# Gated cross-attention with rotary keys, then a quantised feed-forward output

A Trainium2 kernel in raw Bass, and a series of changes to it. Each change is traced through the code, then its result is given.

`projections` takes 4 chunks of 512 latent tokens and 8 chunks of 512 context tokens: Vector normalises a chunk, the Tensor engine transposes it into `turn_ps`, Scalar's `affine` moves it to `tok`, and it is split into high and low parts. `split_product` then sums three high/low products per output tile in `proj_ps`; for a context chunk, four K quads and four V tiles alternate, save that the last chunk takes K's quad 3 before V's tile 2. Scalar copies each sum out, Vector rotates K into `k_rot` and `k_hi`, GpSimd subtracts to make `k_lo`, and Sync stores everything to scratch tensors in DRAM. `attention` then runs 16 head pairs of 16 key steps over that scratch, and `output` applies the output projection and the quantised feed-forward. Counting semaphores order the hand-overs between engines within a block, and slots are chosen by the parity or remainder of a running count.

## The inputs

The reference program's inputs, by name, type and shape:

~~~text
x: float32 [2, 1024, 512]
ctx_1024: float32 [2, 2048, 512]
g_xattn: float32 [1]
g_ffn: float32 [1]
L0_xattn_cos: float32 [2048, 32]
L0_xattn_sin: float32 [2048, 32]
L0_xattn_ln_lat_g: float32 [512]
L0_xattn_ln_lat_b: float32 [512]
L0_xattn_ln_ctx_g: float32 [512]
L0_xattn_ln_ctx_b: float32 [512]
L0_xattn_Wq: float32 [512, 1024]
L0_xattn_Wkv: float32 [512, 2048]
L0_xattn_Wo: float32 [1024, 512]
L0_xattn_bo: float32 [512]
L0_ffn_rhs: float32 [512, 512]
~~~

## The kernel

This version passes the check below. Parts that the changes do not touch are left out, as marked.

~~~python
from contextlib import ExitStack
import concourse.bass as bass
from concourse import mybir
F32 = mybir.dt.float32
F32R = mybir.dt.float32r
BF16 = mybir.dt.bfloat16
ALU = mybir.AluOpType
ACT = mybir.ActivationFunctionType
AX = mybir.AxisListType
P = 128
BATCH = 2
NQ = 1024
NS = 2048
DIM = 512
HEADS = 16
DHEAD = 64
HALF = DHEAD // 2
INNER = HEADS * DHEAD
KT = DIM // P
CH = 512
CT = CH // P
QCH = BATCH * NQ // CH
CCH = BATCH * NS // CH
QUADS = HEADS // 4
PAIRS = HEADS // 2
ALLPAIRS = BATCH * PAIRS
STEPS = NS // P
OT = INNER // P
EPS = 1e-5
SCALE = DHEAD**-0.5
CLIP_LOW = 1.670170079024566e-05
CLIP_HIGH = 59874.14171519782
INT8_MAX = 127.0
ROUND = 12582912.0
# ... lines 35 to 49 left out
):
    q_scr = nc.dram_tensor("q_scr", (BATCH, INNER, 2, NQ), F32, kind="Internal").ap()
    k_scr = nc.dram_tensor("k_scr", (BATCH, QUADS, 4, 4, HALF, NS), F32, kind="Internal").ap()
    v_scr = nc.dram_tensor("v_scr", (BATCH * NS, INNER), F32, kind="Internal").ap()
    sum_scr = nc.dram_tensor("sum_scr", (ALLPAIRS, 2, NQ), F32, kind="Internal").ap()
    rec_scr = nc.dram_tensor("rec_scr", (ALLPAIRS, 2, NQ), F32, kind="Internal").ap()
    o_scr = nc.dram_tensor("o_scr", (BATCH, INNER, NQ), F32, kind="Internal").ap()
    with ExitStack() as ctx:
# ... lines 58 to 72 left out
        kqv_in = [sem(f"kqv_in{i}") for i in range(2)]
        def load_pair(sp, slot, b, quad, j, pair):
            for a in range(2):
                sp.dma_start(k_st[slot][:, a, :].bitcast(F32), k_scr[b, quad, j + a, :, :, :]).then_inc(kqv_in[slot], 16)
                for twice in range(2):
                    sp.dma_start(q_st[slot][twice * DHEAD:(twice + 1) * DHEAD, a, :, :].bitcast(F32),
                                 q_scr[b, bass.ds(pair * P + a * DHEAD, DHEAD), :, :]).then_inc(kqv_in[slot], 16)
            sp.dma_start(v_st[slot][:, :, :],
                         v_scr[bass.ds(b * NS, NS), bass.ds(pair * P, P)].rearrange("(t p) d -> p t d", p=P)
                         ).then_inc(kqv_in[slot], 16)
# ... lines 83 to 120 left out
    def __init__(self, late, sum_scr, rec_scr, o_scr):
        self.late, self.sum_scr, self.rec_scr, self.o_scr = late, sum_scr, rec_scr, o_scr
# ... lines 123 to 136 left out
    def store_output(self, sp, n, b, pair):
        late = self.late
        sp.wait_ge(late.o_made, n + 1)
        sp.dma_start(self.o_scr[b, bass.ds(pair * P, P), :], late.o_out[:, :]).then_inc(late.o_stored, 16)
    def reciprocals(self, dve, n):
        late = self.late
        dve.wait_ge(late.sum_in, 16 * (n + 1))
        if not isinstance(n, int) or n >= 1:
            dve.wait_ge(late.rec_stored, 16 * n)
        dve.reciprocal(late.rec_sq[:, :, :], late.sum_sq[:, :, :]).then_inc(late.rec_made, 1)
    def normalise(self, pool, n):
        late = self.late
        pool.wait_ge(late.rec_in, 32 * (n + 1))
        pool.wait_ge(late.o_copied, n + 1)
        if not isinstance(n, int) or n >= 1:
            pool.wait_ge(late.o_stored, 16 * n)
        pool.tensor_tensor(late.o_out[:, :], late.o_raw[:, :], late.recip[:, :], ALU.mult
                           ).then_inc(late.o_made, 1)
def tools(nc, ctx):
    def sb(name, shape, dt=F32):
        return ctx.enter_context(nc.sbuf_tensor(name, shape, dt))
    def ps(name, shape, dt=F32):
        return ctx.enter_context(nc.psum_tensor(name, shape, dt))
    def sem(name):
        return ctx.enter_context(nc.semaphore(name))
    return sb, ps, sem
def split_product(pe, acc, stationary, moving, waits=((), (), ())):
    terms = [(s, m) for a, b in ((0, 0), (1, 0), (0, 1))
             for s, m in zip(stationary[a], moving[b], strict=True)]
    for n, (s, m) in enumerate(terms):
        if n % KT == 0:
            for sem, value in waits[n // KT]:
                pe.wait_ge(sem, value)
        last = pe.matmul(acc, s, m, start=(n == 0), stop=(n == len(terms) - 1))
    return last
def projections(nc, ctx, x, context, cos_t, sin_t, affines, wq, wkv, q_scr, k_scr, v_scr,
                ident, ident_bf, ones, eps_col, g_xattn, g_ffn, gates, gate_tanh, w_stage, raw, tok, load_pair):
    sb, ps, sem = tools(nc, ctx)
    WST = 2
# ... lines 176 to 187 left out
    QSLOT = 4
    with ExitStack() as latents_only:
# ... lines 190 to 193 left out
        q_lo = lsb("q_lo", [P, QSLOT, CH], F32R)
    v_out = sb("v_out", [P, CT, INNER])
    k_raw = sb("k_raw", [P, 2, 2, CH])
    k_cos = sb("k_cos", [P, 2, CH])
    k_sin = sb("k_sin", [P, 2, CH])
    k_rot = sb("k_rot", [P, 2, 2, CH])
    k_hi = sb("k_hi", [P, 2, 2, CH], F32R)
    k_lo = sb("k_lo", [P, 2, 2, CH], F32R)
    proj_ps = ps("proj_ps", [P, 4, CH])
    turn_ps = ps("turn_ps", [P, KT, CH])
    consts_set = sem("consts_set")
    ident_set = sem("ident_set")
# ... lines 206 to 223 left out
    front_normed = sem("front_normed")
    CHUNK = (slice(0, CT), moments_made, meanvar_made, std_made, rstd_made, normed)
    FRONT = (slice(0, CT // 2), front_moments_made, front_meanvar_made, front_std_made, front_rstd_made, front_normed)
    BACK = (slice(CT // 2, CT),) + CHUNK[1:]
    turned = sem("turned")
    affine_made = sem("affine_made")
    tok_hi_made = sem("tok_hi_made")
    tok_lo_made = sem("tok_lo_made")
    q_summed = sem("q_summed")
    q_hi_made = sem("q_hi_made")
    q_lo_made = sem("q_lo_made")
    q_stored = [sem(f"q_stored{i}") for i in range(QSLOT)]
    v_summed = sem("v_summed")
    v_copied = sem("v_copied")
    v_stored = [sem(f"v_stored{i}") for i in range(CT)]
    k_summed = sem("k_summed")
    k_copied = sem("k_copied")
    k_turning = sem("k_turning")
    k_rotated = sem("k_rotated")
    k_hi_made = sem("k_hi_made")
    k_lo_made = sem("k_lo_made")
    k_stored = [sem(f"k_stored{i}") for i in range(2)]
    MT = INNER // P
    IN_TURN = [(what, j) for j in range(QUADS) for what in "kv"]
    K_AHEAD = IN_TURN[:5] + [("k", 3), ("v", 2), ("v", 3)]
    def last_pass(n):
        return 2 * n + 1 if isinstance(n, int) and n < QCH else n + QCH
    def passes(n):
        return (2 * n, 2 * n + 1) if n < QCH else (n + QCH,)
    def slot_read(eng, n):
        if isinstance(n, int) and n < 2:
            return
        if isinstance(n, int) and n < QCH + 2:
            eng.wait_ge(q_summed, MT * (n - 1))
        else:
            eng.wait_ge(k_summed, QUADS * (n - QCH - 1))
    block = ctx.enter_context(nc.Block())
    @block.sync
    def _(sp):
        def load_chunk(n, slot, src):
            if not isinstance(n, int) or n >= 2:
                sp.wait_ge(turned, KT * (n - 1))
            sp.dma_start(raw[:, slot, :, :], src.rearrange("(t p) d -> p t d", p=P)).then_inc(raw_in[slot], 16)
        def load_rope(c, slot, s0):
            if not isinstance(c, int) or c >= 2:
                sp.wait_ge(k_rotated, 2 * QUADS * (c - 1))
            for f, table in enumerate((cos_t, sin_t)):
                for j in range(4):
                    sp.dma_start(rope[j * HALF:(j + 1) * HALF, slot, f, :],
                                 table[:, bass.ds(s0, CH)]).then_inc(rope_in[slot], 16)
        def load_stage(w):
            s = w % WST
            if w >= WST:
                sp.wait_ge(w_hi_made, w - WST + 1)
                if w - WST < 2:
                    sp.wait_ge(w_lo_made, w - WST + 1)
                else:
                    sp.wait_ge(wkv_lo_made, w - WST - 1)
            if w < 2:
                for k in range(2):
                    row = (2 * w + k) * P
                    sp.dma_start(w_stage[:, s, k * INNER:(k + 1) * INNER], wq[row:row + P, :]).then_inc(stage_in[s], 16)
            else:
                row = (w - 2) * P
                for k in range(2):
                    sp.dma_start(w_stage[:, s, k * INNER:(k + 1) * INNER],
                                 wkv[row:row + P, k * INNER:(k + 1) * INNER]).then_inc(stage_in[s], 16)
        def store_q(n, m):
            g = MT * n + m
            s = g % QSLOT
            b, c0 = n * CH // NQ, n * CH % NQ
            for part, made, t in ((0, q_hi_made, q_hi), (1, q_lo_made, q_lo)):
                sp.wait_ge(made, g + 1)
                sp.dma_start(q_scr[b, m * P:(m + 1) * P, part, c0:c0 + CH],
                             t[:, s, :].bitcast(F32)).then_inc(q_stored[s], 16)
        def chunk_rows(n):
            return x[n * CH:(n + 1) * CH, :] if n < QCH else context[(n - QCH) * CH:(n - QCH + 1) * CH, :]
        sp.dma_start(gates[:, 0:1], g_xattn.broadcast_to((P, 1))).then_inc(gates_in, 16)
        sp.dma_start(gates[:, 1:2], g_ffn.broadcast_to((P, 1))).then_inc(gates_in, 16)
# ... lines 303 to 306 left out
        sp.dma_start(gains[:, :, :], affines).then_inc(gains_in, 16)
        load_stage(0)
        load_stage(1)
        load_chunk(1, 1, chunk_rows(1))
        load_stage(2)
        load_stage(3)
        for n in range(QCH):
            for m in range(MT):
                store_q(n, m)
                if m == 0:
                    load_chunk(n + 2, n % 2, chunk_rows(n + 2))
                if n == 1 and m in (1, 3):
                    load_stage(4 + m // 2)
                if n == 3 and m in (2, 4):
                    load_rope(m // 2 - 1, m // 2 - 1, (m // 2 - 1) * CH)
        def store_v(c, t, tok0):
            sp.wait_ge(v_copied, CT * c + t + 1)
            sp.dma_start(v_scr[bass.ds(tok0 + t * P, P), :], v_out[:, t, :]).then_inc(v_stored[t], 16)
        def store_k(c, quad, b, s0, part):
            s = quad % 2
            made, t = ((k_hi_made, k_hi), (k_lo_made, k_lo))[part]
            sp.wait_ge(made, QUADS * c + quad + 1)
            for half in range(2):
                sp.dma_start(k_scr[b, quad, :, 2 * part + half, :, bass.ds(s0, CH)],
                             t[:, s, half, :].bitcast(F32)).then_inc(k_stored[s], 16)
        def context_chunk(c, slot, ahead, order=IN_TURN):
            b, s0, tok0 = sp.snap(c // 4), sp.snap((c % 4) * CH), sp.snap(c * CH)
            for what, j in order:
                if what == "k":
                    store_k(c, j, b, s0, 0)
                    if order[order.index(("k", j)) + 1][0] == "k":
                        store_k(c, j, b, s0, 1)
                    continue
                store_v(c, j, tok0)
                before = order[order.index(("v", j)) - 1]
                if before[0] == "k":
                    store_k(c, before[1], b, s0, 1)
                if j == 2 and ahead:
                    load_chunk(c + QCH + 2, slot, context[bass.ds(tok0 + 2 * CH, CH), :])
            if ahead:
                load_rope(c + 2, slot, sp.snap(((c + 2) % 4) * CH))
        with sp.Fori(0, CCH // 2 - 1) as i:
            for slot in range(2):
                context_chunk(2 * i + slot, slot, True)
        context_chunk(CCH - 2, 0, False)
        for s in range(QSLOT):
            sp.wait_ge(q_stored[s], 32 * QCH * MT // QSLOT)
        for s in range(CT):
            sp.wait_ge(v_stored[s], 16 * (CCH - 2))
        for s in range(2):
            sp.wait_ge(k_stored[s], 64 * (CCH - 2) * QUADS // 2)
        sp.wait_ge(turned, KT * (QCH + CCH))
        sp.wait_ge(tok_lo_made, QCH + CCH)
        load_pair(sp, 0, 0, 0, 0, 0)
        context_chunk(CCH - 1, 1, False, K_AHEAD)
        for s in range(QSLOT):
            sp.wait_ge(q_stored[s], 32 * QCH * MT // QSLOT)
        for s in range(CT):
            sp.wait_ge(v_stored[s], 16 * CCH)
        for s in range(2):
            sp.wait_ge(k_stored[s], 64 * CCH * QUADS // 2)
    @block.gpsimd
    def _(pool):
# ... lines 370 to 374 left out
        for m in (ident, ident_bf):
            pool.affine_select(out=m[:, :], in_=m[:, :], compare_op=ALU.not_equal, fill=1.0, base=0,
                               pattern=[[-1, P]], channel_multiplier=1).then_inc(ident_set, 1)
        def split_tok(n, slot):
            slot_read(pool, n)
            pool.wait_ge(tok_hi_made, n + 1)
            pool.tensor_tensor(tok_lo[:, slot, :, :], tok[:, :, :], tok_hi[:, slot, :, :].bitcast(F32),
                               ALU.subtract).then_inc(tok_lo_made, 1)
        def split_wkv(w):
            pool.wait_ge(w_hi_made, w + 1)
            k = w - 2
            pool.tensor_tensor(wkv_lo[:, k, :], w_stage[:, w % WST, :], wkv_hi[:, k, :].bitcast(F32),
                               ALU.subtract).then_inc(wkv_lo_made, 1)
        for w in range(2):
            pool.wait_ge(w_hi_made, w + 1)
            pool.tensor_tensor(wq_lo[:, 2 * w:2 * w + 2, :], w_stage[:, w, :],
                               wq_hi[:, 2 * w:2 * w + 2, :].bitcast(F32), ALU.subtract).then_inc(w_lo_made, 1)
        for w in range(2, 6):
            split_wkv(w)
        def context_chunk(c, slot, ahead):
            for j in range(QUADS):
                if not (isinstance(c, int) and c == 0 and j < 2):
                    pool.wait_ge(k_stored[j % 2], 32 * (QUADS * c + j - j % 2))
                pool.wait_ge(k_hi_made, QUADS * c + j + 1)
                pool.tensor_tensor(k_lo[:, j % 2, :, :], k_rot[:, j % 2, :, :],
                                   k_hi[:, j % 2, :, :].bitcast(F32), ALU.subtract).then_inc(k_lo_made, 1)
                if j == 1 and ahead:
                    split_tok(c + QCH + 1, 1 - slot)
        context_chunk(0, 0, True)
        with pool.Fori(0, CCH // 2 - 1) as i:
            for slot in (1, 0):
                context_chunk(2 * i + 2 - slot, slot, True)
        context_chunk(CCH - 1, 1, False)
    @block.scalar
    def _(act):
        def split_weight(w):
            s = w % WST
            act.wait_ge(stage_in[s], 32 * (w // WST + 1))
            dst = wq_hi[:, 2 * w:2 * w + 2, :] if w < 2 else wkv_hi[:, w - 2, :]
            act.activation(dst, w_stage[:, s, :], ACT.Copy).then_inc(w_hi_made, 1)
        def sqrt(p, part=CHUNK):
            tiles, _, meanvar_made, std_made, _, _ = part
            act.wait_ge(meanvar_made, p + 1)
            act.activation(std[:, tiles], meanvar[:, tiles, 1], ACT.Sqrt, bias=eps_col[:, 0:1]).then_inc(std_made, 1)
        def affine(n):
            which = 0 if isinstance(n, int) and n < QCH else 2
            if not isinstance(n, int) or n >= 1:
                act.wait_ge(tok_lo_made, n)
            for k in range(KT):
                act.wait_ge(turned, KT * n + k + 1)
                act.activation(tok[:, k, :], turn_ps[:, k, :], ACT.Identity, bias=gains[:, which + 1, k:k + 1],
                               scale=gains[:, which, k:k + 1]).then_inc(affine_made, 1)
        act.wait_ge(gates_in, 32)
        act.activation(gate_tanh[:, :], gates[:, :], ACT.Tanh)
# ... lines 429 to 438 left out
        for n in range(QCH):
            for m in range(MT):
                g = MT * n + m
                act.wait_ge(q_summed, g + 1)
                if g >= QSLOT:
                    act.wait_ge(q_stored[g % QSLOT], 32 * (g // QSLOT))
                act.activation(q_hi[:, g % QSLOT, :], proj_ps[:, g % 4, :], ACT.Copy).then_inc(q_hi_made, 1)
                if (n, m) == (0, 0):
                    sqrt(2)
                if m == 1 and n + 1 < QCH:
                    sqrt(passes(n + 1)[1])
                if m == 6 and n + 2 <= QCH:
                    sqrt(passes(n + 2)[0])
                if n < 2 and m in (4, 6):
                    split_weight(2 + 2 * n + (m == 6))
                if m == 3:
                    affine(n + 1)
        def context_chunk(c, slot, ahead, order=IN_TURN):
            if ahead:
                sqrt(last_pass(c + QCH + 1))
            for what, j in order:
                if what == "k":
                    if isinstance(c, int) and c == 0 and j == 0:
                        act.wait_ge(q_summed, QCH * MT)
                        for s in range(QSLOT):
                            act.wait_ge(q_stored[s], 32 * QCH * MT // QSLOT)
                    act.wait_ge(k_summed, QUADS * c + j + 1)
                    if not (isinstance(c, int) and c == 0 and j < 2):
                        act.wait_ge(k_turning, QUADS * c + j - 1)
                    act.activation(k_raw[:, j % 2, :, :], proj_ps[:, 2:4, :], ACT.Copy).then_inc(k_copied, 1)
                    continue
                act.wait_ge(v_summed, CT * c + j + 1)
                if not (isinstance(c, int) and c == 0):
                    act.wait_ge(v_stored[j], 16 * c)
                act.activation(v_out[:, j, :], proj_ps[:, 0:2, :], ACT.Copy).then_inc(v_copied, 1)
                if j == 1 and ahead:
                    affine(c + QCH + 1)
        context_chunk(0, 0, True)
        with act.Fori(0, CCH // 2 - 1) as i:
            for slot in (1, 0):
                context_chunk(2 * i + 2 - slot, slot, True)
        act.activation(warm[:, 1:2], eps_col[:, :], ACT.Exp)
        context_chunk(CCH - 1, 1, False, K_AHEAD)
    @block.vector
    def _(dve):
        def measure(n, slot, p, again, part=CHUNK):
            tiles, moments_made, meanvar_made, _, _, normed = part
            if again:
                dve.wait_ge(normed, p)
            elif part is FRONT:
                dve.wait_ge(front_in, 16)
            else:
                dve.wait_ge(raw_in[slot], 16 * chunk_turn(n))
            for t in range(CT)[tiles]:
                last = dve.bn_stats(moments[:, t, :], raw[:, slot, t, :])
            last.then_inc(moments_made, 1)
# ... lines 495 to 499 left out
        def chunk_turn(n):
            return n // 2 + 1
        def normalise(slot, p, part=CHUNK):
            tiles, _, _, std_made, rstd_made, normed = part
            dve.wait_ge(std_made, p + 1)
            dve.reciprocal(rstd[:, tiles], std[:, tiles]).then_inc(rstd_made, 1)
            dve.wait_ge(rstd_made, p + 1)
            for t in range(CT)[tiles]:
                last = dve.tensor_scalar(raw[:, slot, t, :], raw[:, slot, t, :], meanvar[:, t, 0:1],
                                         rstd[:, t:t + 1], ALU.subtract, ALU.mult)
            last.then_inc(normed, 1)
        def tok_split(n, slot):
            slot_read(dve, n)
            for half in range(2):
                rows = slice(half * KT // 2, (half + 1) * KT // 2)
                dve.wait_ge(affine_made, KT * n + rows.stop)
                last = dve.tensor_copy(tok_hi[:, slot, rows, :], tok[:, rows, :])
            last.then_inc(tok_hi_made, 1)
            if isinstance(n, int) and n <= QCH:
                dve.wait_ge(tok_hi_made, n + 1)
                dve.tensor_tensor(tok_lo[:, slot, :, :], tok[:, :, :], tok_hi[:, slot, :, :].bitcast(F32),
                                  ALU.subtract).then_inc(tok_lo_made, 1)
        for p in range(2):
            measure(0, 0, p, p == 1, FRONT)
# ... lines 524 to 528 left out
        for n in range(QCH):
            slot = (n + 1) % 2
            for m in range(MT):
                g = MT * n + m
                dve.wait_ge(q_hi_made, g + 1)
                dve.tensor_tensor(q_lo[:, g % QSLOT, :], proj_ps[:, g % 4, :],
                                  q_hi[:, g % QSLOT, :].bitcast(F32), ALU.subtract).then_inc(q_lo_made, 1)
                if (n, m) == (0, 0):
                    normalise(1, 2)
# ... lines 538 to 547 left out
        def context_chunk(c, slot, ahead):
            p = last_pass(c + QCH + 1)
            if ahead:
                measure(c + QCH + 1, 1 - slot, p, False)
            dve.wait_ge(rope_in[slot], 128 * (c // 2 + 1))
            for j in range(QUADS):
                g = QUADS * c + j
                s = j % 2
                dve.wait_ge(k_copied, g + 1)
                for f, made in ((0, k_cos), (1, k_sin)):
                    last = dve.tensor_tensor(made[:, :, :], k_raw[:, s, :, :],
                                             rope[:, slot, f:f + 1, :].broadcast_to((P, 2, CH)), ALU.mult)
                last.then_inc(k_turning, 1)
                dve.wait_ge(k_turning, g + 1)
                if not (isinstance(c, int) and c == 0 and j < 2):
                    dve.wait_ge(k_lo_made, g - 1)
                dve.tensor_tensor(k_rot[:, s, 0, :], k_cos[:, 0, :], k_sin[:, 1, :], ALU.subtract).then_inc(k_rotated, 1)
                dve.tensor_tensor(k_rot[:, s, 1, :], k_cos[:, 1, :], k_sin[:, 0, :], ALU.add).then_inc(k_rotated, 1)
                dve.wait_ge(k_rotated, 2 * g + 2)
                if not (isinstance(c, int) and c == 0 and j < 2):
                    dve.wait_ge(k_stored[s], 32 * (g - s))
                dve.tensor_copy(k_hi[:, s, :, :], k_rot[:, s, :, :]).then_inc(k_hi_made, 1)
                if j == 0 and ahead:
                    normalise(1 - slot, p)
                if j == 1 and ahead:
                    tok_split(c + QCH + 1, 1 - slot)
        context_chunk(0, 0, True)
        with dve.Fori(0, CCH // 2 - 1) as i:
            for slot in (1, 0):
                context_chunk(2 * i + 2 - slot, slot, True)
        context_chunk(CCH - 1, 1, False)
    @block.tensor
    def _(pe):
        def turn(n, slot):
            halved = isinstance(n, int) and n == 0
            if halved:
                pe.wait_ge(front_normed, 2)
                for k in range(KT):
                    for t in range(CT // 2):
                        pe.transpose(turn_ps[:, k, t * P:(t + 1) * P], raw[:, slot, t, k * P:(k + 1) * P], ident[:, :])
            pe.wait_ge(normed, last_pass(n) + 1)
            for k in range(KT):
                if not isinstance(n, int) or n >= 1:
                    pe.wait_ge(affine_made, KT * (n - 1) + k + 1)
                for t in range(CT // 2 if halved else 0, CT):
                    last = pe.transpose(turn_ps[:, k, t * P:(t + 1) * P], raw[:, slot, t, k * P:(k + 1) * P],
                                        ident[:, :])
                last.then_inc(turned, 1)
        pe.wait_ge(ident_set, 2)
        turn(0, 0)
        pe.wait_ge(w_hi_made, 2)
        for n in range(QCH):
            slot = n % 2
            for m in range(MT):
                g = MT * n + m
                if g >= 4:
                    pe.wait_ge(q_lo_made, g - 3)
                last = split_product(
                    pe, proj_ps[:, g % 4, :],
                    [[w[:, k, m * P:(m + 1) * P] for k in range(KT)] for w in (wq_hi, wq_lo)],
                    [[t[:, slot, k, :] for k in range(KT)] for t in (tok_hi, tok_lo)],
                    [[(tok_hi_made, n + 1)], [(w_lo_made, 2)], [(tok_lo_made, n + 1)]])
                last.then_inc(q_summed, 1)
                if m == 3:
                    turn(n + 1, 1 - slot)
        pe.wait_ge(w_hi_made, 6)
        pe.wait_ge(wkv_lo_made, 4)
        def context_chunk(c, slot, ahead, order=IN_TURN):
            for what, j in order:
                if what == "k":
                    if not (isinstance(c, int) and c == 0 and j == 0):
                        pe.wait_ge(k_copied, QUADS * c + j)
                    for half in range(2):
                        if isinstance(c, int) and c == 0 and j == 0:
                            pe.wait_ge(q_lo_made, QCH * MT - 1 + half)
                        cols = (2 * j + half) * P
                        last = split_product(
                            pe, proj_ps[:, 2 + half, :],
                            [[w[:, k, cols:cols + P] for k in range(KT)] for w in (wkv_hi, wkv_lo)],
                            [[t[:, slot, k, :] for k in range(KT)] for t in (tok_hi, tok_lo)],
                            [[(tok_hi_made, c + QCH + 1)], [], [(tok_lo_made, c + QCH + 1)]])
                    last.then_inc(k_summed, 1)
                    continue
                if not (isinstance(c, int) and c == 0 and j == 0):
                    pe.wait_ge(v_copied, CT * c + j)
                for half in range(2):
                    cols = INNER + half * CH
                    last = split_product(
                        pe, proj_ps[:, half, :],
                        [[t[:, slot, k, j * P:(j + 1) * P] for k in range(KT)] for t in (tok_hi, tok_lo)],
                        [[w[:, k, cols:cols + CH] for k in range(KT)] for w in (wkv_hi, wkv_lo)])
                last.then_inc(v_summed, 1)
                if j == 1 and ahead:
                    turn(c + QCH + 1, 1 - slot)
        context_chunk(0, 0, True)
        with pe.Fori(0, CCH // 2 - 1) as i:
            for slot in (1, 0):
                context_chunk(2 * i + 2 - slot, slot, True)
        context_chunk(CCH - 1, 1, False, K_AHEAD)
def attention(nc, ctx, load_pair, k_st, q_st, v_st, kqv_in, late, ends, gate_tanh, wo, bo, rhs_t,
              rhs_raw, o_scr, ident, ident_bf, ones):
    sb, ps, sem = tools(nc, ctx)
    PSLOT = 4
    k_st.append(sb("k_st1", [P, 2, NS], F32R))
    q_st.append(sb("q_st1", [P, 2, 2, NQ], F32R))
    v_st.append(sb("v_st1", [P, STEPS, P]))
    prob = sb("prob", [P, 2, PSLOT, NQ])
    prob_sum = sb("prob_sum", [P, 2, 2, NQ])
    wo_raw = sb("wo_raw", [P, 2, DIM])
    rhs_int = sb("rhs_int", [P, KT, DIM], BF16)
# ... lines 658 to 683 left out
    KQV = 16 * 7
    WO_PIECES = OT // 2
    def first(n, k=1):
        return isinstance(n, int) and n < k
    def all_pairs(eng, body):
        body(0, 0)
        body(1, 1)
        with eng.Fori(1, ALLPAIRS // 2) as i:
            for slot in range(2):
                body(2 * i + slot, slot)
    block = ctx.enter_context(nc.Block())
    @block.sync
    def _(sp):
        def load(n, slot, b, pair):
            quad, j = sp.snap(pair // 2), sp.snap((pair % 2) * 2)
            if not first(n, 2):
                sp.wait_ge(valued, STEPS * (n - 1))
            load_pair(sp, slot, b, quad, j, pair)
        sp.dma_start(bo_row[:, :], bo.broadcast_to((P, DIM))).then_inc(bo_in, 16)
        sp.dma_start(rhs_raw[:, :, :], rhs_t.rearrange("(t p) k -> p t k", p=P)).then_inc(rhs_in, 16)
# ... lines 704 to 741 left out
        def values(n, slot, s):
            g = STEPS * n + s
            pe.wait_ge(clipped, 2 * g + 2)
            if s == 0 and not first(n):
                pe.wait_ge(late.o_copied, n)
            for half in range(2):
                cols = slice(half * 512, (half + 1) * 512)
                for a in range(2):
                    rows = slice(a * DHEAD, (a + 1) * DHEAD)
                    last = pe.matmul(value_ps[rows, cols], v_st[slot][:, s, rows], prob[:, a, s % PSLOT, cols],
                                     start=(s == 0), stop=(s == STEPS - 1))
            last.then_inc(valued, 1)
# ... lines 754 to 792 left out
    def _(act):
        def exps(n, s):
            for a in range(2):
                g = STEPS * n + s
                act.wait_ge(scored, 2 * g + a + 1)
                if not (first(n) and s < PSLOT):
                    act.wait_ge(valued, g - PSLOT + 1)
                    behind = max(s - PSLOT, 1) if s >= PSLOT else s - PSLOT + 1
                    act.wait_ge(added[a], (STEPS - 1) * n + behind)
                act.activation(prob[:, a, s % PSLOT, :], score_ps[:, a, :], ACT.Exp, scale=SCALE).then_inc(exped, 1)
        def copy_values(n):
            act.wait_ge(valued, STEPS * (n + 1))
            if not first(n):
                act.wait_ge(late.o_made, n)
            act.activation(late.o_raw[:, :], value_ps[:, :], ACT.Copy).then_inc(late.o_copied, 1)
        def copy_sums(n):
            act.wait_ge(summed, n + 1)
            if not first(n):
                act.wait_ge(late.sum_stored, 16 * n)
            act.activation(late.sum_row[:, :], sum_ps[:, :], ACT.Copy).then_inc(late.sum_copied, 1)
        def pair(n, slot):
            exps(n, 0)
            if not first(n):
                copy_values(n - 1)
            for s in range(1, STEPS):
# ... lines 818 to 820 left out
                if isinstance(n, int) and n == 0 and s in range(3, 3 + 2 * WO_PIECES, 2):
                    w = (s - 3) // 2
                    act.wait_ge(wo_in, 16 * (w + 1))
                    act.activation(late.wo_hi[:, 2 * w:2 * w + 2, :], wo_raw[:, :, :], ACT.Copy).then_inc(wo_hi_made, 1)
                if isinstance(n, int) and n == 1 and s == 8:
                    act.wait_ge(rhs_turned, 1)
                    act.activation(late.rhs_qt[:, :, :], rhs_ps, ACT.Copy).then_inc(rhs_copied, 1)
                if isinstance(n, int) and n == 1 and s == 11:
                    act.wait_ge(row_made, 1)
                    act.activation(late.scale_row[:, :], row_ps, ACT.Copy).then_inc(row_copied, 1)
        all_pairs(act, pair)
        copy_values(ALLPAIRS - 1)
        copy_sums(ALLPAIRS - 1)
    def add_probs(eng, a, n, slot, s):
        eng.wait_ge(clipped, 2 * (STEPS * n + s) + a + 1)
        total = prob_sum[:, slot, a, :]
        if s == 1:
            if not first(n, 2):
                eng.wait_ge(summed, n - 1)
            eng.tensor_tensor(total, prob[:, a, 0, :], prob[:, a, 1, :], ALU.add).then_inc(added[a], 1)
        else:
            eng.wait_ge(added[a], (STEPS - 1) * n + s - 1)
            eng.tensor_tensor(total, total, prob[:, a, s % PSLOT, :], ALU.add).then_inc(added[a], 1)
    @block.vector
    def _(dve):
        def quantise_rhs(k):
# ... lines 847 to 865 left out
            if k == 3:
                dve.wait_ge(rhs_step, 5)
                dve.tensor_scalar(rhs_int[:, :, :], rhs_raw[:, :, :], ROUND, None, ALU.subtract).then_inc(rhs_step, 1)
                for t in range(KT):
                    dve.tensor_scalar(diag[:, t, :], ident[:, :], rhs_scale[:, t:t + 1], None,
                                      ALU.mult).then_inc(rhs_step, 1)
        def pair(n, slot):
            for s in range(STEPS):
                for a in range(2):
                    tile = prob[:, a, s % PSLOT, :]
                    dve.wait_ge(exped, 2 * (STEPS * n + s) + a + 1)
                    dve.tensor_scalar(tile, tile, CLIP_LOW, CLIP_HIGH, ALU.max, ALU.min).then_inc(clipped, 1)
                if s >= 1:
                    add_probs(dve, 0, n, slot, s)
                if s == 6 and not first(n):
                    ends.reciprocals(dve, n - 1)
                if isinstance(n, int) and n == 0 and s in (4, 7, 10, 13):
                    quantise_rhs(s // 3 - 1)
        all_pairs(dve, pair)
    @block.gpsimd
    def _(pool):
        def pair(n, slot):
            for s in range(1, STEPS):
                add_probs(pool, 1, n, slot, s)
                if s == 10 and not first(n):
                    ends.normalise(pool, n - 1)
                if isinstance(n, int) and n == 0 and s in range(3, 3 + 2 * WO_PIECES, 2):
                    w = (s - 3) // 2
                    rows = slice(2 * w, 2 * w + 2)
                    pool.wait_ge(wo_hi_made, w + 1)
                    pool.tensor_tensor(late.wo_lo[:, rows, :], wo_raw[:, :, :], late.wo_hi[:, rows, :].bitcast(F32),
                                       ALU.subtract).then_inc(wo_lo_made, 1)
        pool.wait_ge(bo_in, 16)
        pool.tensor_scalar(late.bo_gated[:, :], bo_row[:, :], gate_tanh[:, 0:1], None, ALU.mult)
        all_pairs(pool, pair)
def output(nc, ctx, x, o_scr, out, late, ends, gate_tanh, ident_bf, eps_col):
    sb, ps, sem = tools(nc, ctx)
    TILES = BATCH * NQ // P
    TPB = NQ // P
    DEPTH = 5
    PEELED = 6
    LAST = ALLPAIRS - 1
# ... lines 908 to 938 left out
    CHAIN = 8
# ... lines 940 to 948 left out
    def first(t, k=1):
        return isinstance(t, int) and t < k
    def there(t):
        return not isinstance(t, int) or 0 <= t < TILES
    def all_turns(eng, turn):
        for t in range(PEELED):
            turn(t, [(t - k) % 2 for k in range(DEPTH + 1)])
        with eng.Fori(PEELED // 2, TILES // 2) as i:
            for j in range(2):
                turn(2 * i + j, [(j - k) % 2 for k in range(DEPTH + 1)])
        for t in range(TILES, TILES + DEPTH):
            turn(t, [(t - k) % 2 for k in range(DEPTH + 1)])
    def mid_slot(eng, t):
        return t % 4 if isinstance(t, int) else eng.snap(t % 4)
# ... lines 963 to 965 left out
        def load_x(t, s, row):
            if not first(t, 2):
                sp.wait_ge(biased, t - 1)
            sp.dma_start(x_in[:, s, :], x[bass.ds(row, P), :]).then_inc(x_loaded[s], 16)
# ... lines 970 to 988 left out
    def _(pe):
        def turn(t, slots):
            terms = []
            if there(t - 1):
# ... lines 993 to 996 left out
                terms = [(o[:, s, k, :], w[:, k, :]) for o, w in
                         ((o_hi, late.wo_hi), (o_hi, late.wo_lo), (o_lo, late.wo_hi)) for k in range(OT)]
            def attend(part):
                for n in part:
                    last = pe.matmul(wo_ps[:, slots[1], :], *terms[n], start=(n == 0), stop=(n == 3 * OT - 1))
                return last
# ... lines 1003 to 1025 left out
    def _(act):
        def turn(t, slots):
            if there(t):
                s = slots[0]
                act.wait_ge(late.o_loaded[s], 16 * (t // 2 + 1))
                if not first(t, 2):
                    act.wait_ge(attended, t - 1)
                act.activation(o_hi[:, s, :, :], late.o_in[:, s, :, :], ACT.Copy).then_inc(o_hi_made, 1)
            if there(t - 2):
                s = slots[2]
                act.wait_ge(meanvar_made, t - 1)
                act.activation(std[:, s, :], meanvar[:, s, 1:2], ACT.Sqrt, bias=eps_col[:, 0:1]).then_inc(std_made, 1)
            if there(t - 3):
                s = slots[3]
                act.wait_ge(int_turned, t - 2)
                if not first(t - 3, 2):
                    act.wait_ge(multiplied, t - 4)
                act.activation(y_qt[:, s, :, :], turn_ps[:, s, 0:KT, :], ACT.Copy).then_inc(qt_copied, 1)
            if there(t - 5):
                s = slots[5]
# ... lines 1046 to 1050 left out
    def _(dve):
# ... lines 1052 to 1065 left out
        def finish(t, slots):
            s, s4 = slots[4], mid_slot(dve, t - 4)
            dve.wait_ge(multiplied, t - 3)
            if not first(t - 4, 2):
                dve.wait_ge(res_made, t - 5)
            dve.scalar_tensor_tensor(out=z[:, s, :], in0=ffn_ps[:, s, :], scalar=lgate[:, s4, :],
                                     in1=late.scale_row[:, :], op0=ALU.mult, op1=ALU.mult).then_inc(z_made, 1)
        def quantise(t, slots):
# ... lines 1074 to 1078 left out
            dve.tensor_scalar(y[:, :], x_mid[:, s4, :], meanvar[:, s, 0:1], rstd[:, 0:1],
                              ALU.subtract, ALU.mult).then_inc(chain, 1)
            dve.wait_ge(chain, base + 3)
            dve.tensor_reduce(amax[:, :], y[:, :], AX.X, ALU.max, apply_absolute_value=True).then_inc(chain, 1)
# ... lines 1083 to 1093 left out
            if not first(t - 2, 2):
                dve.wait_ge(int_turned, t - 3)
            dve.tensor_scalar(y_int[:, s, :], y_clip[:, :], ROUND, None, ALU.subtract).then_inc(int_made, 1)
        def turn(t, slots):
            if there(t - 2):
                measure(t, slots)
            if there(t - 4):
                finish(t, slots)
            if there(t - 2):
                quantise(t, slots)
# ... lines 1104 to 1106 left out
    def _(pool):
        def turn(t, slots):
            if there(t):
                s = slots[0]
                pool.wait_ge(o_hi_made, t + 1)
                pool.tensor_tensor(o_lo[:, s, :, :], late.o_in[:, s, :, :], o_hi[:, s, :, :].bitcast(F32),
                                   ALU.subtract).then_inc(o_lo_made, 1)
            if there(t - 1):
                s = slots[1]
# ... lines 1116 to 1128 left out
def kernel(x, ctx_1024, g_xattn, g_ffn, L0_xattn_cos, L0_xattn_sin, L0_xattn_ln_lat_g, L0_xattn_ln_lat_b,
# ... lines 1130 to 1154 left out
    args = [nc.dram_tensor(name, a.shape, mybir.dt.from_np(a.dtype), kind="ExternalInput").ap()
            for name, a in arrays.items()]
    result = nc.dram_tensor("out_dram", (BATCH * NQ, DIM), F32, kind="ExternalOutput").ap()
# ... lines 1158 to 1161 left out
~~~

## The check

Each version is built for the chip and then run in the instruction-level simulator with its race detector on. The run must end, and the outputs must be finite and agree with the reference within bounds. A version can fail by a data race (a PSUM bank conflict among them), a semaphore race, a deadlock, NaN or inf, wrong values, a read of memory that it has not written, or a refusal by the build. The simulator fills memory that was never written with NaN and refuses most reads of bytes that still belong to an earlier tile.

## Change 1, to the kernel above

~~~diff
--- before.py
+++ after.py
@@ -242,10 +242,15 @@
     k_rotated = sem("k_rotated")
     k_hi_made = sem("k_hi_made")
     k_lo_made = sem("k_lo_made")
+    last_k_lo_made = sem("last_k_lo_made")
     k_stored = [sem(f"k_stored{i}") for i in range(2)]
     MT = INNER // P
     IN_TURN = [(what, j) for j in range(QUADS) for what in "kv"]
     K_AHEAD = IN_TURN[:5] + [("k", 3), ("v", 2), ("v", 3)]
+    def banks(what, j, order):
+        first_bank = 2 if what == "k" else 0
+        acc = turn_ps if order is K_AHEAD and j == 3 else proj_ps
+        return acc[:, first_bank:first_bank + 2, :]
     def last_pass(n):
         return 2 * n + 1 if isinstance(n, int) and n < QCH else n + QCH
     def passes(n):
@@ -325,7 +330,10 @@
         def store_k(c, quad, b, s0, part):
             s = quad % 2
             made, t = ((k_hi_made, k_hi), (k_lo_made, k_lo))[part]
-            sp.wait_ge(made, QUADS * c + quad + 1)
+            if part == 1 and isinstance(c, int) and c == CCH - 1 and quad == QUADS - 1:
+                sp.wait_ge(last_k_lo_made, 1)
+            else:
+                sp.wait_ge(made, QUADS * c + quad + 1)
             for half in range(2):
                 sp.dma_start(k_scr[b, quad, :, 2 * part + half, :, bass.ds(s0, CH)],
                              t[:, s, half, :].bitcast(F32)).then_inc(k_stored[s], 16)
@@ -393,6 +401,8 @@
             split_wkv(w)
         def context_chunk(c, slot, ahead):
             for j in range(QUADS):
+                if isinstance(c, int) and c == CCH - 1 and j == QUADS - 1:
+                    continue
                 if not (isinstance(c, int) and c == 0 and j < 2):
                     pool.wait_ge(k_stored[j % 2], 32 * (QUADS * c + j - j % 2))
                 pool.wait_ge(k_hi_made, QUADS * c + j + 1)
@@ -465,12 +475,12 @@
                     act.wait_ge(k_summed, QUADS * c + j + 1)
                     if not (isinstance(c, int) and c == 0 and j < 2):
                         act.wait_ge(k_turning, QUADS * c + j - 1)
-                    act.activation(k_raw[:, j % 2, :, :], proj_ps[:, 2:4, :], ACT.Copy).then_inc(k_copied, 1)
+                    act.activation(k_raw[:, j % 2, :, :], banks(what, j, order), ACT.Copy).then_inc(k_copied, 1)
                     continue
                 act.wait_ge(v_summed, CT * c + j + 1)
                 if not (isinstance(c, int) and c == 0):
                     act.wait_ge(v_stored[j], 16 * c)
-                act.activation(v_out[:, j, :], proj_ps[:, 0:2, :], ACT.Copy).then_inc(v_copied, 1)
+                act.activation(v_out[:, j, :], banks(what, j, order), ACT.Copy).then_inc(v_copied, 1)
                 if j == 1 and ahead:
                     affine(c + QCH + 1)
         context_chunk(0, 0, True)
@@ -567,6 +577,10 @@
                 if not (isinstance(c, int) and c == 0 and j < 2):
                     dve.wait_ge(k_stored[s], 32 * (g - s))
                 dve.tensor_copy(k_hi[:, s, :, :], k_rot[:, s, :, :]).then_inc(k_hi_made, 1)
+                if isinstance(c, int) and c == CCH - 1 and j == QUADS - 1:
+                    dve.wait_ge(k_hi_made, g + 1)
+                    dve.tensor_tensor(k_lo[:, s, :, :], k_rot[:, s, :, :], k_hi[:, s, :, :].bitcast(F32),
+                                      ALU.subtract).then_inc(last_k_lo_made, 1)
                 if j == 0 and ahead:
                     normalise(1 - slot, p)
                 if j == 1 and ahead:
@@ -615,25 +629,27 @@
         def context_chunk(c, slot, ahead, order=IN_TURN):
             for what, j in order:
                 if what == "k":
-                    if not (isinstance(c, int) and c == 0 and j == 0):
+                    if order is K_AHEAD and j == 3:
+                        pe.wait_ge(affine_made, KT * (QCH + CCH))
+                    elif not (isinstance(c, int) and c == 0 and j == 0):
                         pe.wait_ge(k_copied, QUADS * c + j)
                     for half in range(2):
                         if isinstance(c, int) and c == 0 and j == 0:
                             pe.wait_ge(q_lo_made, QCH * MT - 1 + half)
                         cols = (2 * j + half) * P
                         last = split_product(
-                            pe, proj_ps[:, 2 + half, :],
+                            pe, banks(what, j, order)[:, half, :],
                             [[w[:, k, cols:cols + P] for k in range(KT)] for w in (wkv_hi, wkv_lo)],
                             [[t[:, slot, k, :] for k in range(KT)] for t in (tok_hi, tok_lo)],
                             [[(tok_hi_made, c + QCH + 1)], [], [(tok_lo_made, c + QCH + 1)]])
                     last.then_inc(k_summed, 1)
                     continue
-                if not (isinstance(c, int) and c == 0 and j == 0):
+                if not (isinstance(c, int) and c == 0 and j == 0) and not (order is K_AHEAD and j == 3):
                     pe.wait_ge(v_copied, CT * c + j)
                 for half in range(2):
                     cols = INNER + half * CH
                     last = split_product(
-                        pe, proj_ps[:, half, :],
+                        pe, banks(what, j, order)[:, half, :],
                         [[t[:, slot, k, j * P:(j + 1) * P] for k in range(KT)] for t in (tok_hi, tok_lo)],
                         [[w[:, k, cols:cols + CH] for k in range(KT)] for w in (wkv_hi, wkv_lo)])
                 last.then_inc(v_summed, 1)
~~~

For the last context chunk, this change accumulates quad 3 of K and tile 3 of V in `turn_ps`, and moves that quad's `k_lo` subtraction to Vector, signalled by `last_k_lo_made`. Two things are to be checked: whether every `turn_ps` bank has been read by `affine` before these products write it, and whether the Vector write of `k_lo` follows the stores of that slot's earlier contents and precedes its own.

`banks` gives `turn_ps` banks 2 and 3 to K's quad 3 and banks 0 and 1 to V's tile 3. The last `affine` reads of `turn_ps` come from `affine(c + QCH + 1)` in chunk 6, n = 11; at four increments per chunk they bring `affine_made` to 48. The Tensor engine waits for `KT * (QCH + CCH)`, also 48, before quad 3, and `("v", 3)` stands later in `K_AHEAD`. Chunk 7 has `ahead` False, so no transpose follows. Both products therefore write banks already read, and Scalar copies from the same `banks` after `k_summed` 32 and `v_summed` 32.

The last quad is g = 31, slot 1. Each stored quad adds 64 to `k_stored`, so its 15 predecessors in slot 1 give 960; `dve.wait_ge(k_stored[s], 32 * (g - s))` asks 32 × 30 = 960 before `k_hi`, hence before the subtraction. GpSimd's `continue` leaves Vector the only writer for that quad. `store_k` part 1 waits for `last_k_lo_made`, which the subtraction raises. `k_lo_made` ends at 31, and its largest remaining wait is 31, for quad 30.

Verdict: it passes the check.

Result: the version passed the check.

## Change 2, to the kernel above

~~~diff
--- before.py
+++ after.py
@@ -246,6 +246,10 @@
     MT = INNER // P
     IN_TURN = [(what, j) for j in range(QUADS) for what in "kv"]
     K_AHEAD = IN_TURN[:5] + [("k", 3), ("v", 2), ("v", 3)]
+    def banks(what, j, order):
+        first_bank = 2 if what == "k" else 0
+        acc = turn_ps if order is K_AHEAD and j == 3 else proj_ps
+        return acc[:, first_bank:first_bank + 2, :]
     def last_pass(n):
         return 2 * n + 1 if isinstance(n, int) and n < QCH else n + QCH
     def passes(n):
@@ -465,7 +469,7 @@
                     act.wait_ge(k_summed, QUADS * c + j + 1)
                     if not (isinstance(c, int) and c == 0 and j < 2):
                         act.wait_ge(k_turning, QUADS * c + j - 1)
-                    act.activation(k_raw[:, j % 2, :, :], proj_ps[:, 2:4, :], ACT.Copy).then_inc(k_copied, 1)
+                    act.activation(k_raw[:, j % 2, :, :], banks(what, j, order), ACT.Copy).then_inc(k_copied, 1)
                     continue
                 act.wait_ge(v_summed, CT * c + j + 1)
                 if not (isinstance(c, int) and c == 0):
@@ -615,14 +619,16 @@
         def context_chunk(c, slot, ahead, order=IN_TURN):
             for what, j in order:
                 if what == "k":
-                    if not (isinstance(c, int) and c == 0 and j == 0):
+                    if order is K_AHEAD and j == 3:
+                        pe.wait_ge(affine_made, KT * (QCH + CCH))
+                    elif not (isinstance(c, int) and c == 0 and j == 0):
                         pe.wait_ge(k_copied, QUADS * c + j)
                     for half in range(2):
                         if isinstance(c, int) and c == 0 and j == 0:
                             pe.wait_ge(q_lo_made, QCH * MT - 1 + half)
                         cols = (2 * j + half) * P
                         last = split_product(
-                            pe, proj_ps[:, 2 + half, :],
+                            pe, banks(what, j, order)[:, half, :],
                             [[w[:, k, cols:cols + P] for k in range(KT)] for w in (wkv_hi, wkv_lo)],
                             [[t[:, slot, k, :] for k in range(KT)] for t in (tok_hi, tok_lo)],
                             [[(tok_hi_made, c + QCH + 1)], [], [(tok_lo_made, c + QCH + 1)]])
~~~

This change accumulates K's quad 3 of the last context chunk in banks 2 and 3 of `turn_ps`, waiting on `affine_made` instead of `k_copied`, and copies `k_raw` through `banks`. Two things are to be checked: whether every `affine` read of those `turn_ps` banks precedes the matmuls that write them, and whether the Scalar copy into `k_raw` reads, for each quad, the banks the Tensor engine wrote.

`affine(n)` reads `turn_ps` bank k and adds one to `affine_made`, four per chunk; the last call, n = 11, is made in Scalar's chunk 6 and ends at 4 × 12 = 48. The new wait asks `KT * (QCH + CCH)`, which is 48. The Trainium skill's PSUM page says an update attached to an engine instruction fires on its completion, so bank 3's final read is over when the wait ends. Chunk 7 runs with `ahead` False, and no `turn` refills the banks.

Both engines pass the same list `K_AHEAD` for chunk 7, so `order is K_AHEAD and j == 3` holds on both for quad 3: the products fill `turn_ps` banks 2 and 3, and the copy reads those two after `k_summed` 32. Every other quad resolves to `proj_ps[:, 2:4, :]` on both sides.

Quad 3 skips the `k_copied` wait, but quad 2's sums in `proj_ps` banks 2 and 3 are not overwritten: only V tiles 2 and 3 follow, in banks 0 and 1, under `v_copied` 30 and 31.

Verdict: it passes the check.

Result: the version passed the check.

## Change 3, to the kernel above

This one passes the check and is taken as given; later changes start from it.

~~~diff
--- before.py
+++ after.py
@@ -246,6 +246,10 @@
     MT = INNER // P
     IN_TURN = [(what, j) for j in range(QUADS) for what in "kv"]
     K_AHEAD = IN_TURN[:5] + [("k", 3), ("v", 2), ("v", 3)]
+    def banks(what, j, order):
+        first_bank = 2 if what == "k" else 0
+        acc = turn_ps if order is K_AHEAD and j == 3 else proj_ps
+        return acc[:, first_bank:first_bank + 2, :]
     def last_pass(n):
         return 2 * n + 1 if isinstance(n, int) and n < QCH else n + QCH
     def passes(n):
~~~

## Change 4, on top of change 3

~~~diff
--- before.py
+++ after.py
@@ -626,7 +626,7 @@
                             pe.wait_ge(q_lo_made, QCH * MT - 1 + half)
                         cols = (2 * j + half) * P
                         last = split_product(
-                            pe, proj_ps[:, 2 + half, :],
+                            pe, banks(what, j, order)[:, half, :],
                             [[w[:, k, cols:cols + P] for k in range(KT)] for w in (wkv_hi, wkv_lo)],
                             [[t[:, slot, k, :] for k in range(KT)] for t in (tok_hi, tok_lo)],
                             [[(tok_hi_made, c + QCH + 1)], [], [(tok_lo_made, c + QCH + 1)]])
~~~

This change makes the Tensor engine take the accumulator of each K product from `banks`, which gives `turn_ps` for quad 3 of the last context chunk and `proj_ps` otherwise. Two things are to be checked: whether the Scalar copy into `k_raw` reads the banks in which each quad was summed, and whether every `affine` read of `turn_ps` precedes the quad 3 matmuls that write it.

In chunk 7 the Tensor engine runs with `K_AHEAD`, so for `("k", 3)` `banks` returns `turn_ps[:, 2:4, :]`, and both halves of the quad are summed there. Scalar, after `k_summed` 32, still executes `act.activation(k_raw[:, j % 2, :, :], proj_ps[:, 2:4, :], ACT.Copy)`. The last products written to `proj_ps` banks 2 and 3 are those of quad 2 of the same chunk; after it the Tensor engine writes only V tiles to `proj_ps`, in banks 0 and 1. So slot 1 of `k_raw` receives quad 2's keys under quad 3's turn. No wait is violated, and no engine writes those banks during the copy.

The `affine` reads do precede the matmuls: quad 3's first matmul waits for `tok_hi_made` 12, which Vector raises only after `affine_made` 48, the last read.

Vector rotates the misplaced keys, and `store_k` sends them to `k_scr` with b = 1, quad 3, columns 1536 to 2047. The four heads of that quad score a quarter of batch 1's context against another quad's keys, so the output values are wrong.

Verdict: it gives wrong values.

Result: the version gave wrong values.

~~~text
output 0 (2, 1024, 512): relative error 5.389e-02 (under 2e-2 is asked for); farthest at (1, 840, 234): 11.599283218383789 for 0.18921160697937012
~~~
